# A change to a kernel

A Trainium2 kernel in raw Bass. Each change is traced through the code before it is run; then its result is given, and at the end why.

## The inputs

From the reference program:

~~~python
kernel_name = 'mk_vit_tower_d1_tok_img256_r4_9e0397'
~~~

The reference program's inputs, by name, type and shape:

~~~text
x: float32 [64, 128, 64, 3]
L0_tok_ln0_g: float32 [192]
L0_tok_ln0_b: float32 [192]
L0_tok_ln1_g: float32 [128]
L0_tok_ln1_b: float32 [128]
L0_tok_conv1_w: float32 [128, 128, 5, 3]
L0_tok_conv1_b: float32 [128]
L0_tok_conv2_w: float32 [128, 128, 5, 2]
L0_tok_conv2_b: float32 [128]
L0_tok_conv3_w: float32 [256, 128, 5, 2]
L0_tok_conv3_b: float32 [256]
L0_tok_out_w: float32 [128, 64]
L0_tok_out_b: float32 [64]
L0_attn_wqv_w: float32 [1536, 64]
L0_attn_wqv_b: float32 [1536]
L0_attn_wk: float32 [8, 64]
L0_attn_fanin_w: float32 [64, 64]
L0_attn_fanin_b: float32 [64]
L0_ffn_router_w: float32 [32, 64]
L0_ffn_router_b: float32 [32]
L0_ffn_W1: float32 [32, 64, 16]
L0_ffn_b1: float32 [32, 16]
L0_ffn_W2: float32 [32, 16, 64]
L0_ffn_b2: float32 [32, 64]
~~~

## The kernel

This version passes the check below. Parts that the changes do not touch are left out, as marked.

~~~python
from contextlib import ExitStack
import concourse.bass as bass
from concourse import mybir
F32 = mybir.dt.float32
BF16 = mybir.dt.bfloat16
ALU = mybir.AluOpType
ACT = mybir.ActivationFunctionType
AX = mybir.AxisListType
T = 128
J = 64
LAT = 64
HEADS = 8
HW = HEADS * LAT
E, HID = 32, 16
EPS = 1e-5
SB = 16
CHUNKS = T // SB
RING = 4
SLOTS = 2 * CHUNKS * HEADS
NOT_CHOSEN = -1e30
SHARED = [(2, 5), (1, 5), (2, 5), (1, 5), (2, 5), (1, 5), (2, 5), (0, 2, 4, 6)]
assert len(SHARED) == CHUNKS
A_BATCH = sum(len(x) for x in SHARED)
A_PAIR = 2 * A_BATCH
D_PAIR = SLOTS - A_PAIR
PLACES = 3
LEVELS = 6
def shared(slot):
    c, h = slot // HEADS % CHUNKS, slot % HEADS
    return h in SHARED[c]
D_BEFORE = [sum(not shared(x) for x in range(s)) for s in range(SLOTS + 1)]
A_BEFORE = [sum(shared(x) for x in range(s)) for s in range(SLOTS + 1)]
class Steps:
    def __init__(self, names):
        self.names = names.split()
    def after(self, n, name):
        return n * len(self.names) + (self.names.index(name) + 1)
TOK_PE = Steps("conv1 conv2 conv3 turn out")
TOK_ACT = Steps("relu1 relu2 relu3a relu3b turned")
LN = "stat{0}0 stat{0}1 wait{0} aggr{0}0 aggr{0}1 eps{0} "
LN_APPLY = "gain{0}0 gain{0}1 shift{0}0 shift{0}1 "
TOK_DVE = Steps("".join(LN.format(x) + LN_APPLY.format(x) for x in "abc") + LN.format("d") + "norm0 norm1 h")
TOK_POOL = Steps("rstda rstdb rstdc rstdd")
NORM_DVE = Steps("stat0 stat1 wait aggr0 aggr1 eps x0 x1")
NORM_POOL = Steps("rstd hx")
NORM_PE = Steps("turn")
NORM_ACT = Steps("turned0 turned")
HAND_ACT = Steps("xT hx")
K_POOL = Steps("k rest1 part3")
K_ACT = Steps("part1 part2 kTa kTb")
K_PE = Steps("kTa kTb")
Q_PE = Steps("q")
Q_ACT = Steps("qpart1 qpart2")
Q_DVE = Steps("qrest1")
Q_POOL = Steps("qpart3")
AT_PE = Steps("vf vb turna turnb pv")
AT_ACT = Steps("vf vb exp0 exp1 exp2 exp3 exp4 exp5 exp6 exp7 scale0 scale1 scale2 scale3 scale4 scale5 scale6 scale7 turneda turnedb tanh")
AT_DVE = Steps("den rden gate")
EX_PE = Steps("fan turn route turnoh hida hidb out back")
EX_DVE = Steps("h2 stat0 stat1 wait aggr0 aggr1 eps x0 x1 max eq rev max2 noh result")
EX_POOL = Steps("rstd")
EX_ACT = Steps("turned0 turned noh oh relua relub relu0 relu")
KQ_AT = dict(k=0, part1=11, rest1=12, part2=24, part3=25, kTa=44, kTb=46, q=12, qpart1=13, qrest1=14, qpart2=15, qpart3=16)
AT_AT = dict(vf=2, vb=4, exp=8, den=17, scale=18, turna=22, turnb=25, pv=28, tanh=36)
SECOND = 66
EX_AT = dict(fan=39, h2=40, rstd=41, x=50, turn=52, route=55, pick=56, turnoh=58, hida=61, hidb=63, out=66, back=72)
NORM_AT = dict(stat=20, rstd=21, x=32, turn=42, hx=45)
HAND_AT = dict(xT=34, hx=44)
TOK_AT = dict(a=2, conv1=14, b=31, conv2=42, c=54, conv3=65, d=87, turn=99, out=102, root=1, gap=9)
def vit_tower(nc, a, out):
    PAIRS = a["x"].shape[0] // 2
    x_v = a["x"].rearrange("b t f -> t b f")
    out_v = out.rearrange("b t w -> t b w")
    with ExitStack() as ctx:
        def sb(name, shape, dt=F32):
            return ctx.enter_context(nc.sbuf_tensor(name, shape, dt))
        def sem(name):
            return ctx.enter_context(nc.semaphore(name))
        ident = sb("ident", [T, T])
# ... lines 80 to 102 left out
        half = sb("half", [T, 2])
# ... lines 104 to 118 left out
        rstd = {k: sb("rstd" + k, [T, 2]) for k in "abcdne"}
# ... lines 120 to 125 left out
        k = sb("k", [T, HEADS, 2, 32])
        kparts = sb("kparts", [T, HEADS, 2, 3, 32], BF16)
        kT = sb("kT", [T, 2, HEADS, 2, T], BF16)
        qrest = sb("qrest", [T, HW])
        qparts = sb("qparts", [T, 2, 3, HW], BF16)
        flat = sb("flat", [T, RING, SB, HW], BF16)
        absd = sb("absd", [T, 2, 2, 2, SB, 32])
        S = sb("S", [T, 2, HEADS, T])
        P = sb("P", [T, HEADS, T])
        PT = sb("PT", [T, HEADS, T])
        den = sb("den", [T, HEADS])
        den1 = sb("den1", [T, HEADS])
        rden = sb("rden", [T, HEADS])
        v = sb("v", [T, 2, HW])
        th = sb("th", [T, T])
        gT = sb("gT", [T, 2, T])
        h2 = sb("h2", [T, 2, LAT])
        x2 = sb("x2", [T, 2, LAT])
        xa = sb("xa", [T, 2 * T])
        top = sb("top", [T, 2])
# ... lines 146 to 153 left out
        psU = ctx.enter_context(nc.psum_tensor("psU", [T, PLACES, 2, SB, 32], F32))
        psC = ctx.enter_context(nc.psum_tensor("psC", [T, 512], F32))
        psZ = ctx.enter_context(nc.psum_tensor("psZ", [T, 512], F32))
# ... lines 157 to 159 left out
        zeroed = sem("zeroed")
        x_in = sem("x_in")
        stored = sem("stored")
        flat_in = [sem(f"flat_in{n}") for n in range(RING)]
        d_made = sem("d_made")
        d_done = sem("d_done")
        a_made = sem("a_made")
        a_abs = sem("a_abs")
        a_tree = sem("a_tree")
        tok_pe, tok_act, tok_dve, tok_pool = (sem("tok_" + e) for e in ("pe", "act", "dve", "pool"))
        norm_pe, norm_act, norm_dve, norm_pool = (sem("norm_" + e) for e in ("pe", "act", "dve", "pool"))
        hand_act = sem("hand_act")
        keys_pe, keys_act, keys_pool = (sem("keys_" + e) for e in ("pe", "act", "pool"))
        queries_pe, queries_act, queries_dve, queries_pool = (sem("queries_" + e) for e in ("pe", "act", "dve", "pool"))
        at_pe, at_act, at_dve = (sem("at_" + e) for e in ("pe", "act", "dve"))
# ... lines 175 to 185 left out
        READY = 18
        LOADED = 16 * (len(weights) + len(parts_of))
# ... lines 188 to 204 left out
            def load_x(p):
                sp.wait_ge(tok_dve, TOK_DVE.after(p - 1, "gaina1"))
                sp.dma_start(xin[:, :, :], x_v[:, bass.ds(2 * p, 2), :]).then_inc(x_in, 16)
# ... lines 208 to 234 left out
        def _(pe):
            bank = [None]
            def take_bank(reader, value):
                if bank[0] is not None:
                    pe.wait_ge(*bank[0])
                bank[0] = (reader, value)
            def unit(i, slot):
                b, c, hd = slot // 64, slot // HEADS % CHUNKS, slot % HEADS
                if slot % 64 == 0:
                    pe.wait_ge(keys_act, K_ACT.after(2 * i + b, "kTb"))
                if hd == 0:
                    pe.wait_ge(flat_in[c % RING], 48 * (4 * i + (slot // HEADS) // RING + 1))
                if slot % 64 == 64 - RING * HEADS and not (isinstance(i, int) and 2 * i + b + 1 == 2 * PAIRS):
                    pe.wait_ge(queries_pool, Q_POOL.after(2 * i + b + 1, "qpart3"))
                if slot >= PLACES:
                    before, j = slot - PLACES, i
                else:
                    before, j = max(s for s in range(SLOTS) if s % PLACES == slot), i - 1
                if isinstance(j, int) and j < 0:
                    pass
                elif shared(before):
                    pe.wait_ge(a_abs, A_PAIR * j + A_BEFORE[before + 1])
                else:
                    pe.wait_ge(d_done, D_PAIR * j + D_BEFORE[before + 1])
                dst, made = psU[:, slot % PLACES], a_made if shared(slot) else d_made
                for hf in range(2):
                    lo = hd * LAT + hf * 32
                    mm = nc.tensor.matmul(dst[:, hf], kT[0:99, b, hd, hf, :],
                                          flat[0:99, c % RING, :, lo:lo + 32], start=True, stop=True)
                mm.then_inc(made, 1)
            def tok(p, slot):
                n = slot - TOK_AT["conv1"]
                if 0 <= n < 15:
                    dy, m = n // 3, n % 3
                    dx, o, w0, wn = ((1, 0, 0, 3), (0, 1, 0, 2), (2, 0, 1, 2))[m]
                    if n == 0:
                        pe.wait_ge(tok_dve, TOK_DVE.after(p, "shifta1"))
                        if not (isinstance(p, int) and p == 0):
                            pe.wait_ge(tok_dve, TOK_DVE.after(p - 1, "h"))
                    o_v = psC[:, 0:6 * J].rearrange("p (b j w) -> p b j w", b=2, w=3)
                    mm = nc.tensor.matmul(o_v[:, :, :, o:o + wn], w1[:, 3 * dy + dx, :],
                                          c1in[:, :, dy:dy + J, w0:w0 + wn], start=(n == 0), stop=(n == 14))
                    if n == 14:
                        mm.then_inc(tok_pe, 1)
                n = slot - TOK_AT["conv2"]
                if 0 <= n < 10:
                    if n == 0:
                        pe.wait_ge(tok_act, TOK_ACT.after(p, "relu1"))
                        pe.wait_ge(tok_dve, TOK_DVE.after(p, "shiftb1"))
                    dy, dx = n // 2, n % 2
                    mm = nc.tensor.matmul(psC[:, 0:4 * J].rearrange("p (b j w) -> p b j w", b=2, w=2),
                                          w2[:, n, :], c2in[:, :, dy:dy + J, dx:dx + 2],
                                          start=(n == 0), stop=(n == 9))
                    if n == 9:
                        mm.then_inc(tok_pe, 1)
                n = slot - TOK_AT["conv3"]
                if 0 <= n < 20:
                    if n == 0:
                        pe.wait_ge(tok_act, TOK_ACT.after(p, "relu2"))
                        pe.wait_ge(tok_dve, TOK_DVE.after(p, "shiftc1"))
                    hf, m = n // 10, n % 10
                    dy, dx = m // 2, m % 2
                    mm = nc.tensor.matmul(psC[:, hf * T:hf * T + T].rearrange("p (b j) -> p b j", b=2),
                                          w3[:, m, hf * T:hf * T + T], c3in[:, :, dy:dy + J, dx],
                                          start=(m == 0), stop=(m == 9))
                    if n == 19:
                        mm.then_inc(tok_pe, 1)
                if slot == TOK_AT["turn"]:
                    pe.wait_ge(tok_act, TOK_ACT.after(p, "relu3b"))
                    pe.wait_ge(tok_dve, TOK_DVE.after(p, "norm1"))
                    for b in range(2):
                        mm = nc.tensor.transpose(psC[:, b * T:b * T + T], resn[:, b, :], ident[:, :])
                    mm.then_inc(tok_pe, 1)
                if slot == TOK_AT["out"]:
                    pe.wait_ge(tok_act, TOK_ACT.after(p, "turned"))
                    for b in range(2):
                        mm = nc.tensor.matmul(psC[:, b * LAT:b * LAT + LAT], resT[:, b, :], wout[:, :],
                                              start=True, stop=True)
                    mm.then_inc(tok_pe, 1)
# ... lines 314 to 319 left out
            def kq(p, b, slot):
                g = 2 * p + b
                for n, name in enumerate(("kTa", "kTb")):
                    if slot == KQ_AT[name]:
                        take_bank(keys_act, K_ACT.after(g, name))
                        pe.wait_ge(keys_pool, K_POOL.after(g, "part3"))
                        for m in range(8):
                            mm = nc.tensor.transpose(
                                psZb[0:96, m * T:m * T + T],
                                kparts[:, 4 * n + m // 2, m % 2, :, :].rearrange("p a w -> p (a w)"), ident_b[:, :])
                        mm.then_inc(keys_pe, 1)
                if slot == KQ_AT["q"]:
                    take_bank(queries_dve, Q_DVE.after(g, "qrest1"))
                    pe.wait_ge(norm_act, NORM_ACT.after(p, "turned"))
                    nc.tensor.matmul(psZ[:, :], x1T[0:65, b * T:b * T + T], wqv[0:65, 0:HW],
                                     start=True, stop=True).then_inc(queries_pe, 1)
            def attend(p, b, slot):
                g = 2 * p + b
                for n, name in enumerate(("vf", "vb")):
                    if slot == AT_AT[name]:
                        take_bank(at_act, AT_ACT.after(g, name))
                        pe.wait_ge(hand_act, HAND_ACT.after(p, "xT"))
                        nc.tensor.matmul(psZ[:, :], x1T_late[0:65, b * T:b * T + T],
                                         wqv[0:65, (1 + n) * HW:(2 + n) * HW],
                                         start=True, stop=True).then_inc(at_pe, 1)
                for n, name in enumerate(("turna", "turnb")):
                    if slot == AT_AT[name]:
                        take_bank(at_act, AT_ACT.after(g, ("turneda", "turnedb")[n]))
                        pe.wait_ge(at_act, AT_ACT.after(g, ("scale3", "scale7")[n]))
                        for m in range(4):
                            mm = nc.tensor.transpose(psZ[:, m * T:m * T + T], P[:, 4 * n + m, :], ident[:, :])
                        mm.then_inc(at_pe, 1)
                n = slot - AT_AT["pv"]
                if 0 <= n < HEADS:
                    if n == 0:
                        take_bank(at_dve, AT_DVE.after(g, "gate"))
                        pe.wait_ge(at_act, AT_ACT.after(g, "turnedb"))
                    nc.tensor.matmul(psZ[0:LAT, 0:T], v[:, 1, n * LAT:n * LAT + LAT], P[:, n, :],
                                     start=(n == 0), stop=False)
                    mm = nc.tensor.matmul(psZ[0:LAT, 0:T], v[:, 0, n * LAT:n * LAT + LAT], PT[:, n, :],
                                          start=False, stop=(n == HEADS - 1))
                    if n == HEADS - 1:
                        mm.then_inc(at_pe, 1)
            def experts(p, slot):
                if slot == EX_AT["fan"]:
                    take_bank(ex_dve, EX_DVE.after(p, "h2"))
                    pe.wait_ge(at_dve, AT_DVE.after(2 * p + 1, "gate"))
                    for b in range(2):
                        mm = nc.tensor.matmul(psZ[:, b * LAT:b * LAT + LAT], gT[0:65, b, :], wfan[0:65, :],
                                              start=True, stop=True)
                    mm.then_inc(ex_pe, 1)
                if slot == EX_AT["turn"]:
                    take_bank(ex_act, EX_ACT.after(p, "turned"))
                    pe.wait_ge(ex_dve, EX_DVE.after(p, "x1"))
                    nc.tensor.transpose(psZ[:, 0:T], x2[:, :, :].rearrange("p b w -> p (b w)"),
                                        ident[:, :]).then_inc(ex_pe, 1)
                if slot == EX_AT["route"]:
                    take_bank(ex_dve, EX_DVE.after(p, "eq"))
                    for b in range(2):
                        mm = nc.tensor.matmul(psZ[:, b * E:b * E + E], xa[0:65, b * T:b * T + T], wroute[0:65, :],
                                              start=True, stop=True)
                    mm.then_inc(ex_pe, 1)
                if slot == EX_AT["turnoh"]:
                    take_bank(ex_act, EX_ACT.after(p, "oh"))
                    pe.wait_ge(ex_dve, EX_DVE.after(p, "noh"))
                    for b in range(2):
                        mm = nc.tensor.transpose(psZ[0:E, b * T:b * T + T], noh[:, b, :], ident[:, :])
                    mm.then_inc(ex_pe, 1)
                for n, name in enumerate(("hida", "hidb")):
                    if slot == EX_AT[name]:
                        take_bank(ex_act, EX_ACT.after(p, ("relua", "relub")[n]))
                        for m in range(2):
                            q = 2 * n + m
                            mm = nc.tensor.matmul(psZ[:, m * 256:m * 256 + 256], we1[:, q * T:q * T + T], xa[:, :],
                                                  start=True, stop=True)
                        mm.then_inc(ex_pe, 1)
                if slot == EX_AT["out"]:
                    take_bank(ex_act, EX_ACT.after(p, "relu"))
                    for q in range(4):
                        nc.tensor.matmul(psZ[0:LAT, 0:256], we2[:, q, :], hT[:, q, :], start=(q == 0), stop=False)
                    nc.tensor.matmul(psZ[0:LAT, 0:256], be2[:, :], ohT[:, :], start=False,
                                     stop=True).then_inc(ex_pe, 1)
                if slot == EX_AT["back"]:
                    take_bank(ex_dve, EX_DVE.after(p, "result"))
                    nc.tensor.transpose(psZ[:, 0:2 * LAT], fT[:, :], ident[:, :]).then_inc(ex_pe, 1)
            def prologue():
                pe.wait_ge(loaded, LOADED)
# ... lines 407 to 414 left out
                    tok(1, s)
            def iteration(i, late=True, tokens=True, ahead=True):
                if not isinstance(i, int) or i > 0:
                    if KQ_AT["kTb"] > AT_AT["pv"]:
                        bank[0] = (keys_act, K_ACT.after(2 * i, "kTb"))
                    else:
                        bank[0] = (at_dve, AT_DVE.after(2 * i - 2, "gate"))
                for s in range(SLOTS):
                    unit(i, s)
                    if late:
                        attend(i - 1, 1, s)
                    kq(i, 1, s)
                    if late:
# ... lines 428 to 435 left out
            def epilogue():
                for s in range(SLOTS):
                    attend(PAIRS - 1, 1, s)
                    experts(PAIRS - 1, s)
            program(pe, prologue, iteration, epilogue)
        @block.scalar
        def _(act):
            def unit(i, slot):
                if not shared(slot):
                    return
                n = A_BEFORE[slot]
                act.wait_ge(a_made, A_PAIR * i + n + 1)
                if n % 2 == 0 and not (isinstance(i, int) and i == 0 and n < 4):
                    act.wait_ge(a_tree, LEVELS * (A_BATCH * i + n // 2 - 1))
                nc.scalar.activation(absd[:, n // 2 % 2, n % 2], psU[:, slot % PLACES], ACT.Abs).then_inc(a_abs, 1)
            def tok(p, slot):
                if slot == TOK_AT["conv1"] + 15:
                    act.wait_ge(tok_pe, TOK_PE.after(p, "conv1"))
                    nc.scalar.activation(y1[:, :, :], psC[:, 0:6 * J].rearrange("p (b f) -> p b f", b=2), ACT.Relu,
                                         bias=b1[:, 0:1]).then_inc(tok_act, 1)
                if slot == TOK_AT["conv2"] + 10:
                    act.wait_ge(tok_pe, TOK_PE.after(p, "conv2"))
                    nc.scalar.activation(y2[:, :, :], psC[:, 0:4 * J].rearrange("p (b f) -> p b f", b=2), ACT.Relu,
                                         bias=b2[:, 0:1]).then_inc(tok_act, 1)
                if slot == TOK_AT["conv3"] + 20:
                    act.wait_ge(tok_pe, TOK_PE.after(p, "conv3"))
                    for hf in range(2):
                        nc.scalar.activation(res[:, :, hf * J:hf * J + J],
                                             psC[:, hf * T:hf * T + T].rearrange("p (b j) -> p b j", b=2), ACT.Relu,
                                             bias=b3[:, hf:hf + 1]).then_inc(tok_act, 1)
                if slot == TOK_AT["turn"] + 1:
                    act.wait_ge(tok_pe, TOK_PE.after(p, "turn"))
                    nc.scalar.activation(resT[:, :, :], psC[:, 0:2 * T].rearrange("p (b t) -> p b t", b=2),
                                         ACT.Identity, bias=ln1b_col[:, 0:1], scale=ln1g_col[:, 0:1])\
                        .then_inc(tok_act, 1)
            def norm(p, slot):
                if slot == NORM_AT["turn"] + 1:
                    act.wait_ge(norm_pe, NORM_PE.after(p, "turn"))
                    if not (isinstance(p, int) and p == 0):
                        act.wait_ge(hand_act, HAND_ACT.after(p - 1, "xT"))
                    for b in range(2):
                        nc.scalar.activation(x1T[0:LAT, b * T:b * T + T], psZ[b * LAT:b * LAT + LAT, 0:T],
                                             ACT.Copy).then_inc(norm_act, 1)
            def hand(p, slot):
                if slot == HAND_AT["xT"]:
# ... lines 481 to 489 left out
            def kq(p, b, slot):
# ... lines 491 to 497 left out
                for n, name in enumerate(("kTa", "kTb")):
                    if slot == KQ_AT[name] + 1:
                        act.wait_ge(keys_pe, K_PE.after(g, name))
                        if not (isinstance(p, int) and p == 0):
                            act.wait_ge(d_made, D_PAIR * (p - 1) + D_BEFORE[64 * (b + 1)])
                        nc.scalar.activation(kT[0:96, b, 4 * n:4 * n + 4, :, :].rearrange("p h a t -> p (h a t)"),
                                             psZb[0:96, 0:8 * T], ACT.Copy).then_inc(keys_act, 1)
                if slot == KQ_AT["qpart1"]:
                    act.wait_ge(queries_pe, Q_PE.after(g, "q"))
                    if not (isinstance(p, int) and p == 0):
                        act.wait_ge(flat_in[RING - 1], 48 * (4 * (p - 1) + 2 * b + 2))
                        act.wait_ge(flat_in[RING - 2], 48 * (4 * (p - 1) + 2 * b + 2))
                        act.wait_ge(flat_in[RING - 3], 48 * (4 * (p - 1) + 2 * b + 2))
                        act.wait_ge(flat_in[RING - 4], 48 * (4 * (p - 1) + 2 * b + 2))
                    nc.scalar.activation(qparts[:, b, 0, :], psZ[:, :], ACT.Copy).then_inc(queries_act, 1)
                if slot == KQ_AT["qpart2"]:
                    act.wait_ge(queries_dve, Q_DVE.after(g, "qrest1"))
                    nc.scalar.activation(qparts[:, b, 1, :], qrest[:, :], ACT.Copy).then_inc(queries_act, 1)
            def attend(p, b, slot):
                g = 2 * p + b
                for n, name in enumerate(("vf", "vb")):
                    if slot == AT_AT[name] + 1:
                        act.wait_ge(at_pe, AT_PE.after(g, name))
                        nc.scalar.activation(v[:, n, :], psZ[:, :], ACT.Copy).then_inc(at_act, 1)
                n = slot - AT_AT["exp"]
                if 0 <= n < HEADS:
                    if n == 0:
                        act.wait_ge(d_done, D_PAIR * p + D_BEFORE[64 * (b + 1)])
                        act.wait_ge(a_tree, LEVELS * (A_BATCH * p + A_BATCH // 2 * (b + 1)))
                    nc.scalar.activation(P[:, n, :], S[:, b, n, :], ACT.Exp, scale=-1.0 / 8.0,
                                         accum_out=den[:, n:n + 1]).then_inc(at_act, 1)
                n = slot - AT_AT["scale"]
                if 0 <= n < HEADS:
                    if n == 0:
                        act.wait_ge(at_dve, AT_DVE.after(g, "rden"))
                    nc.scalar.activation(P[:, n, :], P[:, n, :], ACT.Copy, scale=rden[:, n:n + 1]).then_inc(at_act, 1)
                for n, name in enumerate(("turna", "turnb")):
                    if slot == AT_AT[name] + 1:
                        act.wait_ge(at_pe, AT_PE.after(g, name))
                        nc.scalar.activation(PT[:, 4 * n:4 * n + 4, :].rearrange("p h t -> p (h t)"), psZ[:, :],
                                             ACT.Copy).then_inc(at_act, 1)
                if slot == AT_AT["tanh"]:
                    act.wait_ge(at_pe, AT_PE.after(g, "pv"))
                    if not (isinstance(g, int) and g == 0):
                        act.wait_ge(at_dve, AT_DVE.after(g - 1, "gate"))
                    nc.scalar.activation(th[0:LAT, :], psZ[0:LAT, 0:T], ACT.Tanh, scale=0.851).then_inc(at_act, 1)
            def experts(p, slot):
                if slot == EX_AT["turn"] + 1:
                    act.wait_ge(ex_pe, EX_PE.after(p, "turn"))
                    for b in range(2):
                        nc.scalar.activation(xa[0:LAT, b * T:b * T + T], psZ[b * LAT:b * LAT + LAT, 0:T],
                                             ACT.Copy).then_inc(ex_act, 1)
                if slot == EX_AT["turnoh"] + 1:
                    act.wait_ge(ex_pe, EX_PE.after(p, "turnoh"))
                    nc.scalar.activation(xa[96:128, :], psZ[0:E, 0:2 * T], ACT.Copy).then_inc(ex_act, 1)
                    nc.scalar.activation(ohT[0:E, :], psZ[0:E, 0:2 * T], ACT.Identity, bias=one[0:E, 0:1],
                                         scale=-1.0).then_inc(ex_act, 1)
                for n, name in enumerate(("hida", "hidb")):
                    if slot == EX_AT[name] + 1:
                        act.wait_ge(ex_pe, EX_PE.after(p, name))
                        nc.scalar.activation(hT[:, 2 * n:2 * n + 2, :].rearrange("p a t -> p (a t)"), psZ[:, :],
                                             ACT.Relu).then_inc(ex_act, 1)
                if slot == EX_AT["out"] + 1:
                    act.wait_ge(ex_pe, EX_PE.after(p, "out"))
                    for b in range(2):
                        nc.scalar.activation(fT[b * LAT:b * LAT + LAT, :], psZ[0:LAT, b * T:b * T + T],
                                             ACT.Relu).then_inc(ex_act, 1)
# ... lines 565 to 597 left out
        def _(dve):
            def unit(i, slot):
                if shared(slot):
                    return
                b, c, hd = slot // 64, slot // HEADS % CHUNKS, slot % HEADS
                n = D_BEFORE[slot]
                if slot % 64 == 0 and not (isinstance(i, int) and i == 0):
                    dve.wait_ge(at_act, AT_ACT.after(2 * i + b - 2, "exp7"))
                dve.wait_ge(d_made, D_PAIR * i + n + 1)
                nc.vector.tensor_reduce(S[:, b, hd, SB * c:SB * c + SB],
                                        psU[:, slot % PLACES].rearrange("p a s w -> p s a w"), AX.XY, ALU.add,
                                        apply_absolute_value=True).then_inc(d_done, 1)
            def stats(x, name, sm, after):
                for b in range(2):
                    nc.vector.bn_stats(st[name][:, b, :], x[:, b, :]).then_inc(sm, 1)
                dve.wait_ge(sm, after("stat1"))
                nc.vector.memset(spare[:, :], 0.0).then_inc(sm, 1)
                for b in range(2):
                    nc.vector.bn_aggr(mv[name][:, b, :], st[name][:, b, :]).then_inc(sm, 1)
                dve.wait_ge(sm, after("aggr1"))
                nc.vector.tensor_scalar_add(ve[name][:, :], mv[name][:, :, 1], EPS).then_inc(sm, 1)
            def affine(x, name, g, bb, dst, n, p):
                for b in range(2):
                    nc.vector.scalar_tensor_tensor(lt[:, b, 0:n], x[:, b, :], mv[name][:, b, 0:1], g[:, :],
                                                   ALU.subtract, ALU.mult).then_inc(tok_dve, 1)
                dve.wait_ge(tok_pool, TOK_POOL.after(p, "rstd" + name))
                for b in range(2):
                    dve.wait_ge(tok_dve, TOK_DVE.after(p, f"gain{name}{b}"))
                    nc.vector.scalar_tensor_tensor(dst[:, b, 2:2 + J, :].rearrange("p j w -> p (j w)"),
                                                   lt[:, b, 0:n], rstd[name][:, b:b + 1], bb[:, :],
                                                   ALU.mult, ALU.add).then_inc(tok_dve, 1)
            def tok(p, slot):
                def after(name):
                    return lambda s: TOK_DVE.after(p, s[:-1] + name + s[-1])
                if slot == TOK_AT["a"]:
                    dve.wait_ge(x_in, 16 * (p + 1))
                    if not (isinstance(p, int) and p == 0):
                        dve.wait_ge(tok_dve, TOK_DVE.after(p - 1, "h"))
                    stats(xin, "a", tok_dve, after("a"))
                if slot == TOK_AT["a"] + TOK_AT["gap"]:
                    affine(xin, "a", ln0g, ln0b, c1in, 3 * J, p)
                if slot == TOK_AT["b"]:
                    dve.wait_ge(tok_act, TOK_ACT.after(p, "relu1"))
                    stats(y1, "b", tok_dve, after("b"))
                if slot == TOK_AT["b"] + TOK_AT["gap"]:
                    affine(y1, "b", ln0g, ln0b, c2in, 3 * J, p)
                if slot == TOK_AT["c"]:
                    dve.wait_ge(tok_act, TOK_ACT.after(p, "relu2"))
                    stats(y2, "c", tok_dve, after("c"))
                if slot == TOK_AT["c"] + TOK_AT["gap"]:
                    affine(y2, "c", ln1g, ln1b, c3in, 2 * J, p)
                if slot == TOK_AT["d"]:
                    dve.wait_ge(tok_act, TOK_ACT.after(p, "relu3b"))
                    stats(res, "d", tok_dve, after("d"))
                if slot == TOK_AT["d"] + TOK_AT["gap"]:
                    dve.wait_ge(tok_pool, TOK_POOL.after(p, "rstdd"))
                    for b in range(2):
                        nc.vector.tensor_scalar(resn[:, b, :], res[:, b, :], mv["d"][:, b, 0:1], rstd["d"][:, b:b + 1],
                                                ALU.subtract, ALU.mult).then_inc(tok_dve, 1)
                if slot == TOK_AT["out"] + 1:
                    dve.wait_ge(tok_pe, TOK_PE.after(p, "out"))
                    if not (isinstance(p, int) and p == 0):
                        dve.wait_ge(norm_pool, NORM_POOL.after(p - 1, "hx"))
                    nc.vector.tensor_tensor(h[:, :, :], psC[:, 0:2 * LAT].rearrange("p (b w) -> p b w", b=2),
                                            bout[:, :, :], ALU.add).then_inc(tok_dve, 1)
# ... lines 663 to 681 left out
            def attend(p, b, slot):
                g = 2 * p + b
                if slot == AT_AT["den"]:
                    dve.wait_ge(at_act, AT_ACT.after(g, "exp7"))
                    nc.vector.tensor_scalar_add(den1[:, :], den[:, :], 1.0).then_inc(at_dve, 1)
                    dve.wait_ge(at_dve, AT_DVE.after(g, "den"))
                    nc.vector.reciprocal(rden[:, :], den1[:, :]).then_inc(at_dve, 1)
                if slot == AT_AT["tanh"] + 1:
                    dve.wait_ge(at_act, AT_ACT.after(g, "tanh"))
                    nc.vector.scalar_tensor_tensor(gT[0:LAT, b, :], th[0:LAT, :], 1.0, psZ[0:LAT, 0:T],
                                                   ALU.add, ALU.mult).then_inc(at_dve, 1)
            def experts(p, slot):
                def done(name):
                    return EX_DVE.after(p, name)
                zr = psZ[:, 0:2 * E].rearrange("p (b e) -> p b e", b=2)
                zl = psZ[:, 0:2 * LAT].rearrange("p (b w) -> p b w", b=2)
                if slot == EX_AT["h2"]:
                    dve.wait_ge(ex_pe, EX_PE.after(p, "fan"))
                    dve.wait_ge(hand_act, HAND_ACT.after(p, "hx"))
                    nc.vector.scalar_tensor_tensor(h2[:, :, :], zl, 0.5, hx_late[:, :, :],
                                                   ALU.mult, ALU.add).then_inc(ex_dve, 1)
                    dve.wait_ge(ex_dve, done("h2"))
                    stats(h2, "e", ex_dve, done)
                if slot == EX_AT["x"]:
                    dve.wait_ge(ex_pool, EX_POOL.after(p, "rstd"))
                    for b in range(2):
                        nc.vector.tensor_scalar(x2[:, b, :], h2[:, b, :], mv["e"][:, b, 0:1], rstd["e"][:, b:b + 1],
                                                ALU.subtract, ALU.mult).then_inc(ex_dve, 1)
                if slot == EX_AT["pick"]:
                    dve.wait_ge(ex_pe, EX_PE.after(p, "route"))
                    nc.vector.tensor_reduce(top[:, :], zr, AX.X, ALU.max).then_inc(ex_dve, 1)
                    dve.wait_ge(ex_dve, done("max"))
                    nc.vector.tensor_tensor(eq[:, :, :], zr, top[:, :].unsqueeze(2).broadcast_to([T, 2, E]),
                                            ALU.is_ge).then_inc(ex_dve, 1)
                    dve.wait_ge(ex_dve, done("eq"))
                    nc.vector.tensor_tensor(rev[:, :, :], eq[:, :, :], rank[:, :, :], ALU.mult).then_inc(ex_dve, 1)
                    dve.wait_ge(ex_dve, done("rev"))
                    nc.vector.tensor_reduce(top2[:, :], rev[:, :, :], AX.X, ALU.max).then_inc(ex_dve, 1)
                    dve.wait_ge(ex_dve, done("max2"))
                    nc.vector.tensor_tensor(noh[:, :, :], rev[:, :, :], top2[:, :].unsqueeze(2).broadcast_to([T, 2, E]),
                                            ALU.is_lt).then_inc(ex_dve, 1)
                if slot == EX_AT["back"] + 1:
                    dve.wait_ge(ex_pe, EX_PE.after(p, "back"))
                    if not (isinstance(p, int) and p == 0):
                        dve.wait_ge(stored, 16 * p)
                    nc.vector.tensor_tensor(result[:, :, :], zl, h2[:, :, :], ALU.add).then_inc(ex_dve, 1)
# ... lines 728 to 779 left out
        def _(pool):
            def unit(i, slot):
                if not shared(slot) or A_BEFORE[slot] % 2 == 0:
                    return
                b, c, hd = slot // 64, slot // HEADS % CHUNKS, slot % HEADS
                n = A_BEFORE[slot]
                heads = SHARED[c]
                first = heads[heads.index(hd) - 1]
                buf = n // 2 % 2
                base = LEVELS * (A_BATCH * i + n // 2)
                pool.wait_ge(a_abs, A_PAIR * i + n + 1)
                t = absd[:, buf]
                lo, hi = (t[:, :, m].rearrange("p u s w -> p u (s w)") for m in range(2))
                nc.gpsimd.tensor_tensor(lo, lo, hi, ALU.add).then_inc(a_tree, 1)
                w = 32
                for level in range(1, LEVELS):
                    w //= 2
                    lo, hi = t[:, :, 0, :, 0:w], t[:, :, 0, :, w:2 * w]
                    dst = lo
                    if level == LEVELS - 1:
                        dst = S[:, b, first:hd + 1:hd - first, SB * c:SB * c + SB].unsqueeze(3)
                        if slot % 64 < 8 and not (isinstance(i, int) and i == 0):
                            pool.wait_ge(at_act, AT_ACT.after(2 * i + b - 2, "exp7"))
                    pool.wait_ge(a_tree, base + level)
                    nc.gpsimd.tensor_tensor(dst, lo, hi, ALU.add).then_inc(a_tree, 1)
            def root(name, dve_sem, value, pool_sem):
                pool.wait_ge(dve_sem, value)
                nc.gpsimd.tensor_tensor(rstd[name][:, :], ve[name][:, :], half[:, :], ALU.pow).then_inc(pool_sem, 1)
            def tok(p, slot):
                for name in "abcd":
                    if slot == TOK_AT[name] + TOK_AT["root"]:
                        root(name, tok_dve, TOK_DVE.after(p, "eps" + name), tok_pool)
# ... lines 812 to 840 left out
            def experts(p, slot):
                if slot == EX_AT["rstd"]:
                    root("e", ex_dve, EX_DVE.after(p, "eps"), ex_pool)
# ... lines 844 to 875 left out
    def rows(v, *shape):
        return np.broadcast_to(np.reshape(v, (1,) + shape), (T,) + shape)
    def taps(w):
        w = np.transpose(w, (1, 2, 3, 0))
        return w.reshape(w.shape[0], -1, w.shape[3])
    def with_bias(w, b):
        return np.concatenate([w, np.reshape(b, (1, -1))], axis=0)
# ... lines 883 to 906 left out
def kernel(**inputs):
# ... lines 908 to 912 left out
    aps = {name: nc.dram_tensor("in_" + name, v.shape, mb.dt.from_np(v.dtype), kind="ExternalInput").ap()
           for name, v in arrays.items()}
    out = nc.dram_tensor("out_h", (arrays["x"].shape[0], T, LAT), F32, kind="ExternalOutput").ap()
# ... lines 916 to 919 left out
~~~

## The check

Each version is built for the chip and then run in the instruction-level simulator with its race detector on. The run must end, and the outputs must be finite and agree with the reference within bounds. A version can fail by a data race, a semaphore race, a deadlock, NaN or inf, wrong values, a read of memory that it has not written, or a refusal by the build. The simulator fills memory that was never written with NaN and refuses most reads of bytes that still belong to an earlier tile.

## Change 1, to the kernel above

~~~diff
--- before.py
+++ after.py
@@ -18,18 +18,25 @@
 RING = 4
 SLOTS = 2 * CHUNKS * HEADS
 NOT_CHOSEN = -1e30
-SHARED = [(2, 5), (1, 5), (2, 5), (1, 5), (2, 5), (1, 5), (2, 5), (0, 2, 4, 6)]
-assert len(SHARED) == CHUNKS
-A_BATCH = sum(len(x) for x in SHARED)
-A_PAIR = 2 * A_BATCH
+SHARED = 2 * [(2, 5), (1, 5), (2, 5), (1, 5), (2, 5), (1, 5), (2, 5), (0, 2, 4, 6)]
+assert len(SHARED) == 2 * CHUNKS and all(len(x) % 2 == 0 and HEADS - 1 not in x for x in SHARED)
+A_PAIR = sum(len(x) for x in SHARED)
+TREES = A_PAIR // 2
 D_PAIR = SLOTS - A_PAIR
+SPLIT = 2 * CHUNKS * [(0, 4, 7)]
+PART = 6
 PLACES = 3
+GROUPS = 3
+assert TREES % GROUPS == 0
 LEVELS = 6
 def shared(slot):
-    c, h = slot // HEADS % CHUNKS, slot % HEADS
-    return h in SHARED[c]
+    return slot % HEADS in SHARED[slot // HEADS]
+def split(slot):
+    return slot % HEADS in SPLIT[slot // HEADS] and not shared(slot)
 D_BEFORE = [sum(not shared(x) for x in range(s)) for s in range(SLOTS + 1)]
 A_BEFORE = [sum(shared(x) for x in range(s)) for s in range(SLOTS + 1)]
+C_BEFORE = [PART * sum(split(x) for x in range(s)) for s in range(SLOTS + 1)]
+C_PAIR = C_BEFORE[SLOTS]
 class Steps:
     def __init__(self, names):
         self.names = names.split()
@@ -54,19 +61,21 @@
 Q_DVE = Steps("qrest1")
 Q_POOL = Steps("qpart3")
 AT_PE = Steps("vf vb turna turnb pv")
-AT_ACT = Steps("vf vb exp0 exp1 exp2 exp3 exp4 exp5 exp6 exp7 scale0 scale1 scale2 scale3 scale4 scale5 scale6 scale7 turneda turnedb tanh")
-AT_DVE = Steps("den rden gate")
+AT_ACT = Steps("vf vb exp0 exp1 exp2 exp3 exp4 exp5 exp6 exp7 scale0 scale1 scale2 scale3 scale4 scale5 scale6 scale7 turneda turnedb half tanh")
+AT_DVE = Steps("den rden sum gate")
 EX_PE = Steps("fan turn route turnoh hida hidb out back")
 EX_DVE = Steps("h2 stat0 stat1 wait aggr0 aggr1 eps x0 x1 max eq rev max2 noh result")
 EX_POOL = Steps("rstd")
 EX_ACT = Steps("turned0 turned noh oh relua relub relu0 relu")
+def spread(slot, at, length, count):
+    return [n for n in range(count) if at + n * length // count == slot]
 KQ_AT = dict(k=0, part1=11, rest1=12, part2=24, part3=25, kTa=44, kTb=46, q=12, qpart1=13, qrest1=14, qpart2=15, qpart3=16)
-AT_AT = dict(vf=2, vb=4, exp=8, den=17, scale=18, turna=22, turnb=25, pv=28, tanh=36)
+AT_AT = dict(vf=2, vb=4, exp=8, exp_len=8, den=17, scale=18, scale_len=8, turna=22, turnb=25, pv=28, pv_len=8, half=36, sum=37, tanh=39, gate=41)
 SECOND = 66
-EX_AT = dict(fan=39, h2=40, rstd=41, x=50, turn=52, route=55, pick=56, turnoh=58, hida=61, hidb=63, out=66, back=72)
+EX_AT = dict(fan=43, h2=44, rstd=45, x=50, turn=52, route=55, pick=56, turnoh=58, hida=61, hidb=63, out=66, back=72)
 NORM_AT = dict(stat=20, rstd=21, x=32, turn=42, hx=45)
 HAND_AT = dict(xT=34, hx=44)
-TOK_AT = dict(a=2, conv1=14, b=31, conv2=42, c=54, conv3=65, d=87, turn=99, out=102, root=1, gap=9)
+TOK_AT = dict(a=2, conv1=14, len1=15, b=31, conv2=42, len2=10, c=54, conv3=65, len3=20, d=87, turn=99, out=102, root=1, gap=9)
 def vit_tower(nc, a, out):
     PAIRS = a["x"].shape[0] // 2
     x_v = a["x"].rearrange("b t f -> t b f")
@@ -129,14 +138,16 @@
         qrest = sb("qrest", [T, HW])
         qparts = sb("qparts", [T, 2, 3, HW], BF16)
         flat = sb("flat", [T, RING, SB, HW], BF16)
-        absd = sb("absd", [T, 2, 2, 2, SB, 32])
+        absd = sb("absd", [T, GROUPS, 2, 2, SB, 32])
+        unread = sb("unread", [T, 2, 32], BF16)
         S = sb("S", [T, 2, HEADS, T])
-        P = sb("P", [T, HEADS, T])
-        PT = sb("PT", [T, HEADS, T])
+        P = sb("P", [T, HEADS, 2, T])
         den = sb("den", [T, HEADS])
         den1 = sb("den1", [T, HEADS])
         rden = sb("rden", [T, HEADS])
-        v = sb("v", [T, 2, HW])
+        v = sb("v", [T, HEADS, 2, LAT])
+        o_half = sb("o_half", [T, T])
+        o = sb("o", [T, T])
         th = sb("th", [T, T])
         gT = sb("gT", [T, 2, T])
         h2 = sb("h2", [T, 2, LAT])
@@ -163,6 +174,7 @@
         flat_in = [sem(f"flat_in{n}") for n in range(RING)]
         d_made = sem("d_made")
         d_done = sem("d_done")
+        c_done = sem("c_done")
         a_made = sem("a_made")
         a_abs = sem("a_abs")
         a_tree = sem("a_tree")
@@ -256,6 +268,8 @@
                     pe.wait_ge(a_abs, A_PAIR * j + A_BEFORE[before + 1])
                 else:
                     pe.wait_ge(d_done, D_PAIR * j + D_BEFORE[before + 1])
+                    if split(before):
+                        pe.wait_ge(c_done, C_PAIR * j + C_BEFORE[before + 1])
                 dst, made = psU[:, slot % PLACES], a_made if shared(slot) else d_made
                 for hf in range(2):
                     lo = hd * LAT + hf * 32
@@ -263,8 +277,7 @@
                                           flat[0:99, c % RING, :, lo:lo + 32], start=True, stop=True)
                 mm.then_inc(made, 1)
             def tok(p, slot):
-                n = slot - TOK_AT["conv1"]
-                if 0 <= n < 15:
+                for n in spread(slot, TOK_AT["conv1"], TOK_AT["len1"], 15):
                     dy, m = n // 3, n % 3
                     dx, o, w0, wn = ((1, 0, 0, 3), (0, 1, 0, 2), (2, 0, 1, 2))[m]
                     if n == 0:
@@ -276,8 +289,7 @@
                                           c1in[:, :, dy:dy + J, w0:w0 + wn], start=(n == 0), stop=(n == 14))
                     if n == 14:
                         mm.then_inc(tok_pe, 1)
-                n = slot - TOK_AT["conv2"]
-                if 0 <= n < 10:
+                for n in spread(slot, TOK_AT["conv2"], TOK_AT["len2"], 10):
                     if n == 0:
                         pe.wait_ge(tok_act, TOK_ACT.after(p, "relu1"))
                         pe.wait_ge(tok_dve, TOK_DVE.after(p, "shiftb1"))
@@ -287,8 +299,7 @@
                                           start=(n == 0), stop=(n == 9))
                     if n == 9:
                         mm.then_inc(tok_pe, 1)
-                n = slot - TOK_AT["conv3"]
-                if 0 <= n < 20:
+                for n in spread(slot, TOK_AT["conv3"], TOK_AT["len3"], 20):
                     if n == 0:
                         pe.wait_ge(tok_act, TOK_ACT.after(p, "relu2"))
                         pe.wait_ge(tok_dve, TOK_DVE.after(p, "shiftc1"))
@@ -347,17 +358,15 @@
                         take_bank(at_act, AT_ACT.after(g, ("turneda", "turnedb")[n]))
                         pe.wait_ge(at_act, AT_ACT.after(g, ("scale3", "scale7")[n]))
                         for m in range(4):
-                            mm = nc.tensor.transpose(psZ[:, m * T:m * T + T], P[:, 4 * n + m, :], ident[:, :])
+                            mm = nc.tensor.transpose(psZ[:, m * T:m * T + T], P[:, 4 * n + m, 0, :], ident[:, :])
                         mm.then_inc(at_pe, 1)
-                n = slot - AT_AT["pv"]
-                if 0 <= n < HEADS:
+                for n in spread(slot, AT_AT["pv"], AT_AT["pv_len"], HEADS):
                     if n == 0:
-                        take_bank(at_dve, AT_DVE.after(g, "gate"))
+                        take_bank(at_dve, AT_DVE.after(g, "sum"))
                         pe.wait_ge(at_act, AT_ACT.after(g, "turnedb"))
-                    nc.tensor.matmul(psZ[0:LAT, 0:T], v[:, 1, n * LAT:n * LAT + LAT], P[:, n, :],
-                                     start=(n == 0), stop=False)
-                    mm = nc.tensor.matmul(psZ[0:LAT, 0:T], v[:, 0, n * LAT:n * LAT + LAT], PT[:, n, :],
-                                          start=False, stop=(n == HEADS - 1))
+                    mm = nc.tensor.matmul(psZ[:, 0:2 * T], v[:, n, :, :].rearrange("p a w -> p (a w)"),
+                                          P[:, n, :, :].rearrange("p a t -> p (a t)"),
+                                          start=(n == 0), stop=(n == HEADS - 1))
                     if n == HEADS - 1:
                         mm.then_inc(at_pe, 1)
             def experts(p, slot):
@@ -418,7 +427,7 @@
                     if KQ_AT["kTb"] > AT_AT["pv"]:
                         bank[0] = (keys_act, K_ACT.after(2 * i, "kTb"))
                     else:
-                        bank[0] = (at_dve, AT_DVE.after(2 * i - 2, "gate"))
+                        bank[0] = (at_dve, AT_DVE.after(2 * i - 2, "sum"))
                 for s in range(SLOTS):
                     unit(i, s)
                     if late:
@@ -441,23 +450,30 @@
         @block.scalar
         def _(act):
             def unit(i, slot):
+                if split(slot):
+                    b, c, hd = slot // 64, slot // HEADS % CHUNKS, slot % HEADS
+                    act.wait_ge(d_made, D_PAIR * i + D_BEFORE[slot + 1])
+                    for s in range(PART):
+                        q = SB * c + s
+                        nc.scalar.activation(unread[:, :, :], psU[:, slot % PLACES, :, s, :], ACT.Abs,
+                                             accum_out=S[:, b, hd, q:q + 1]).then_inc(c_done, 1)
                 if not shared(slot):
                     return
                 n = A_BEFORE[slot]
                 act.wait_ge(a_made, A_PAIR * i + n + 1)
-                if n % 2 == 0 and not (isinstance(i, int) and i == 0 and n < 4):
-                    act.wait_ge(a_tree, LEVELS * (A_BATCH * i + n // 2 - 1))
-                nc.scalar.activation(absd[:, n // 2 % 2, n % 2], psU[:, slot % PLACES], ACT.Abs).then_inc(a_abs, 1)
+                if n % 2 == 0 and not (isinstance(i, int) and i == 0 and n < 2 * GROUPS):
+                    act.wait_ge(a_tree, LEVELS * (TREES * i + n // 2 - (GROUPS - 1)))
+                nc.scalar.activation(absd[:, n // 2 % GROUPS, n % 2], psU[:, slot % PLACES], ACT.Abs).then_inc(a_abs, 1)
             def tok(p, slot):
-                if slot == TOK_AT["conv1"] + 15:
+                if slot == TOK_AT["conv1"] + TOK_AT["len1"]:
                     act.wait_ge(tok_pe, TOK_PE.after(p, "conv1"))
                     nc.scalar.activation(y1[:, :, :], psC[:, 0:6 * J].rearrange("p (b f) -> p b f", b=2), ACT.Relu,
                                          bias=b1[:, 0:1]).then_inc(tok_act, 1)
-                if slot == TOK_AT["conv2"] + 10:
+                if slot == TOK_AT["conv2"] + TOK_AT["len2"]:
                     act.wait_ge(tok_pe, TOK_PE.after(p, "conv2"))
                     nc.scalar.activation(y2[:, :, :], psC[:, 0:4 * J].rearrange("p (b f) -> p b f", b=2), ACT.Relu,
                                          bias=b2[:, 0:1]).then_inc(tok_act, 1)
-                if slot == TOK_AT["conv3"] + 20:
+                if slot == TOK_AT["conv3"] + TOK_AT["len3"]:
                     act.wait_ge(tok_pe, TOK_PE.after(p, "conv3"))
                     for hf in range(2):
                         nc.scalar.activation(res[:, :, hf * J:hf * J + J],
@@ -518,29 +534,32 @@
                 for n, name in enumerate(("vf", "vb")):
                     if slot == AT_AT[name] + 1:
                         act.wait_ge(at_pe, AT_PE.after(g, name))
-                        nc.scalar.activation(v[:, n, :], psZ[:, :], ACT.Copy).then_inc(at_act, 1)
-                n = slot - AT_AT["exp"]
-                if 0 <= n < HEADS:
+                        nc.scalar.activation(v[:, :, 1 - n, :], psZ[:, :].rearrange("p (h w) -> p h w", h=HEADS),
+                                             ACT.Copy).then_inc(at_act, 1)
+                for n in spread(slot, AT_AT["exp"], AT_AT["exp_len"], HEADS):
                     if n == 0:
                         act.wait_ge(d_done, D_PAIR * p + D_BEFORE[64 * (b + 1)])
-                        act.wait_ge(a_tree, LEVELS * (A_BATCH * p + A_BATCH // 2 * (b + 1)))
-                    nc.scalar.activation(P[:, n, :], S[:, b, n, :], ACT.Exp, scale=-1.0 / 8.0,
+                        act.wait_ge(a_tree, LEVELS * (TREES * p + A_BEFORE[64 * (b + 1)] // 2))
+                        act.wait_ge(c_done, C_PAIR * p + C_BEFORE[64 * (b + 1)])
+                    nc.scalar.activation(P[:, n, 0, :], S[:, b, n, :], ACT.Exp, scale=-1.0 / 8.0,
                                          accum_out=den[:, n:n + 1]).then_inc(at_act, 1)
-                n = slot - AT_AT["scale"]
-                if 0 <= n < HEADS:
+                for n in spread(slot, AT_AT["scale"], AT_AT["scale_len"], HEADS):
                     if n == 0:
                         act.wait_ge(at_dve, AT_DVE.after(g, "rden"))
-                    nc.scalar.activation(P[:, n, :], P[:, n, :], ACT.Copy, scale=rden[:, n:n + 1]).then_inc(at_act, 1)
+                    nc.scalar.activation(P[:, n, 0, :], P[:, n, 0, :], ACT.Copy, scale=rden[:, n:n + 1]).then_inc(at_act, 1)
                 for n, name in enumerate(("turna", "turnb")):
                     if slot == AT_AT[name] + 1:
                         act.wait_ge(at_pe, AT_PE.after(g, name))
-                        nc.scalar.activation(PT[:, 4 * n:4 * n + 4, :].rearrange("p h t -> p (h t)"), psZ[:, :],
-                                             ACT.Copy).then_inc(at_act, 1)
-                if slot == AT_AT["tanh"]:
+                        nc.scalar.activation(P[:, 4 * n:4 * n + 4, 1, :],
+                                             psZ[:, :].rearrange("p (h t) -> p h t", h=4), ACT.Copy).then_inc(at_act, 1)
+                if slot == AT_AT["half"]:
                     act.wait_ge(at_pe, AT_PE.after(g, "pv"))
                     if not (isinstance(g, int) and g == 0):
-                        act.wait_ge(at_dve, AT_DVE.after(g - 1, "gate"))
-                    nc.scalar.activation(th[0:LAT, :], psZ[0:LAT, 0:T], ACT.Tanh, scale=0.851).then_inc(at_act, 1)
+                        act.wait_ge(at_dve, AT_DVE.after(g - 1, "sum"))
+                    nc.scalar.activation(o_half[0:LAT, :], psZ[LAT:2 * LAT, T:2 * T], ACT.Copy).then_inc(at_act, 1)
+                if slot == AT_AT["tanh"]:
+                    act.wait_ge(at_dve, AT_DVE.after(g, "sum"))
+                    nc.scalar.activation(th[0:LAT, :], o[0:LAT, :], ACT.Tanh, scale=0.851).then_inc(at_act, 1)
             def experts(p, slot):
                 if slot == EX_AT["turn"] + 1:
                     act.wait_ge(ex_pe, EX_PE.after(p, "turn"))
@@ -604,8 +623,9 @@
                 if slot % 64 == 0 and not (isinstance(i, int) and i == 0):
                     dve.wait_ge(at_act, AT_ACT.after(2 * i + b - 2, "exp7"))
                 dve.wait_ge(d_made, D_PAIR * i + n + 1)
-                nc.vector.tensor_reduce(S[:, b, hd, SB * c:SB * c + SB],
-                                        psU[:, slot % PLACES].rearrange("p a s w -> p s a w"), AX.XY, ALU.add,
+                lo = PART if split(slot) else 0
+                nc.vector.tensor_reduce(S[:, b, hd, SB * c + lo:SB * c + SB],
+                                        psU[:, slot % PLACES, :, lo:, :].rearrange("p a s w -> p s a w"), AX.XY, ALU.add,
                                         apply_absolute_value=True).then_inc(d_done, 1)
             def stats(x, name, sm, after):
                 for b in range(2):
@@ -686,9 +706,15 @@
                     nc.vector.tensor_scalar_add(den1[:, :], den[:, :], 1.0).then_inc(at_dve, 1)
                     dve.wait_ge(at_dve, AT_DVE.after(g, "den"))
                     nc.vector.reciprocal(rden[:, :], den1[:, :]).then_inc(at_dve, 1)
-                if slot == AT_AT["tanh"] + 1:
+                if slot == AT_AT["sum"]:
+                    dve.wait_ge(at_act, AT_ACT.after(g, "half"))
+                    if not (isinstance(g, int) and g == 0):
+                        dve.wait_ge(at_dve, AT_DVE.after(g - 1, "gate"))
+                    nc.vector.tensor_tensor(o[0:LAT, :], psZ[0:LAT, 0:T], o_half[0:LAT, :], ALU.add)\
+                        .then_inc(at_dve, 1)
+                if slot == AT_AT["gate"]:
                     dve.wait_ge(at_act, AT_ACT.after(g, "tanh"))
-                    nc.vector.scalar_tensor_tensor(gT[0:LAT, b, :], th[0:LAT, :], 1.0, psZ[0:LAT, 0:T],
+                    nc.vector.scalar_tensor_tensor(gT[0:LAT, b, :], th[0:LAT, :], 1.0, o[0:LAT, :],
                                                    ALU.add, ALU.mult).then_inc(at_dve, 1)
             def experts(p, slot):
                 def done(name):
@@ -783,10 +809,10 @@
                     return
                 b, c, hd = slot // 64, slot // HEADS % CHUNKS, slot % HEADS
                 n = A_BEFORE[slot]
-                heads = SHARED[c]
+                heads = SHARED[slot // HEADS]
                 first = heads[heads.index(hd) - 1]
-                buf = n // 2 % 2
-                base = LEVELS * (A_BATCH * i + n // 2)
+                buf = n // 2 % GROUPS
+                base = LEVELS * (TREES * i + n // 2)
                 pool.wait_ge(a_abs, A_PAIR * i + n + 1)
                 t = absd[:, buf]
                 lo, hi = (t[:, :, m].rearrange("p u s w -> p u (s w)") for m in range(2))
~~~

### Trace

1. Hunks in order.
- Constants: SHARED doubled, TREES, SPLIT, PART=6, GROUPS=3, C_BEFORE, C_PAIR.
- Steps: "half" added to AT_ACT, "sum" to AT_DVE; `spread`; AT_AT, EX_AT, TOK_AT slots.
- Buffers: absd has three groups; new unread, o_half, o; PT merged into P; v reshaped.
- New semaphore c_done.
- PE unit: extra c_done wait before a psU place is reused.
- PE tok: loops through `spread`.
- PE attend: one pv matmul per head into `psZ[:, 0:2 * T]`; bank released by "sum".
- PE iteration: else branch renamed.
- ACT unit: six Abs reads of psU with accum_out into S; a_tree wait rewritten.
- ACT tok and attend: v and P indexing, c_done wait, half, tanh.
- DVE unit: reduce over `lo:`. DVE attend: sum, gate.
- Pool unit: heads, buf, base.

2. Constants. One batch has 7×2+4 = 18 shared slots, so A_PAIR = 36, TREES = 18, 18 % 3 = 0, D_PAIR = 92. Head 7 is in no tuple, and both asserts hold. Split slots: heads 0, 4, 7 in chunks 0–6 (21) and head 7 in chunk 7 (1), 22 per batch; C_PAIR = 6×44 = 264. `spread` with length equal to count gives at + n, the old slots. A_BATCH is replaced at all its printed uses; iteration, hand, prologue and epilogue are partly left out.

3. Space. Per partition: absd +8192 B, unread +128, o_half and o +1024, P unchanged against P plus PT (8192), v unchanged. The total cannot be formed, since lines 80–125 are left out.

4. Layout of psU. Shape [T, 3, 2, 16, 32] fp32: a place is 1024 fp32 = 4 KiB. Each hf half is 512 fp32 = 2 KiB, one bank, the output of one matmul. Sample row s sits in both halves, at bytes 128·s to 128·s+127 of each. All 128 partitions, hence all four quadrants, are used.

5. The split slot: are the two readers of a place ordered? ACT:
`act.wait_ge(d_made, D_PAIR * i + D_BEFORE[slot + 1])`, then reads `psU[:, slot % PLACES, :, s, :]` for s = 0..5.
DVE:
`dve.wait_ge(d_made, D_PAIR * i + n + 1)`, then reads `psU[:, slot % PLACES, :, lo:, :]` with lo = 6.
- Slot 0, i = 0: head 0, not in (2, 5), split. ACT waits d_made ≥ 1; DVE waits d_made ≥ 1. Place 0.
- Slot 4: D_BEFORE[5] = 4 (slots 0, 1, 3, 4); DVE n+1 = 3+1 = 4. Place 1.
- Slot 64: D_BEFORE[65] = 47 on both engines. Place 1.
- Slot 127: 92 on both engines. Place 1.

One increment, `mm.then_inc(made, 1)`, releases both. ACT reads bytes 0–767 of each half, DVE bytes 768–2047 of the same halves: disjoint columns of the same two banks and quadrants. The DVE unit has no c_done wait. Its only other wait is at_act "exp7" of batch 2i+b−2, at slot%64 == 0, an event of the previous iteration. The ACT split block has no d_done wait; the d_done wait at exp0 covers `D_BEFORE[64 * (b + 1)]` of the batch already finished. PE's c_done and d_done waits come three slots later and order only the next write. The Trainium skill, PSUM — Partial Sum Buffer, states that a ScalarE read and a VectorE read of one bank and quadrant collide, also on disjoint columns, and that the guard goes by bank, not address. Before the change each place had one reader, ACT for shared slots and DVE for the rest. This is an unordered PSUM bank conflict, first at slot 0 of iteration 0 and 44 times per pair.

6. Neighbours on ACT. The six activations all write `unread[:, :, :]` with no wait between them, and successive split slots repeat it. Whether same-engine writes to the same bytes complete in order, the Trainium skill does not say beyond calling the ScalarE queue FIFO; this is a second possible race of the same letter. The accum_out targets `S[:, b, hd, q:q + 1]` are fp32 [128, 1], columns 16c..16c+5; DVE writes 16c+6..16c+15. Together they cover the 16 columns. Input PSUM fp32, output SBUF bf16: legal for ScalarE.

7. c_done counts. PE at slot 3 (before = 0, split) waits c_done ≥ C_BEFORE[1] = 6. At slot 1 of iteration i, before = 127, j = i−1: 264(i−1)+264. At slots 0 and 2, before = 126 and 125: 126 is head 6 of chunk 7, shared; 125 is head 5, neither. exp0 waits 264p+132 for b = 0 and 264p+264 for b = 1, increments from earlier ACT instructions. Only ACT increments c_done; every value is reachable.

8. absd ring. ACT at n = 6 writes group 0 again and waits a_tree ≥ 6×(3−2) = 6, tree 0 finished. At i = 1, n = 0: 6×(18−2) = 96, trees 0..15 finished, and tree 15 last used group 0. At n = 34: group 17 % 3 = 2, wait 6×15 covers tree 14. Pool's `buf = n // 2 % GROUPS` matches. The exp wait gives 6×(18p+9) and 6×(18p+18), as before. The ring is ordered.

9. pv values. lhsT is [128, 128] with columns 0:64 = v[.,0] = vb (`1 - n` for n = 1) and 64:128 = vf. rhs is [P | PT], 256 columns, within one bank. Block rows 0:64, columns 0:T is vbᵀP; block rows 64:128, columns T:2T is vfᵀPT. Their sum equals the old accumulation. `start=(n == 0)` covers all four quadrants.

10. psZ after pv. ACT half waits at_pe "pv" and reads `psZ[LAT:2 * LAT, T:2 * T]`; DVE sum waits at_act "half", then reads `psZ[0:LAT, 0:T]`. The next `take_bank` waits at_dve "sum", which follows half. tanh and gate read o in SBUF only. sum has one PSUM input, and gate's two SBUF inputs start at partition 0. Both orders on this bank are closed by printed waits.

11. o, o_half, th. o_half is rewritten after "sum" of g−1; o after "gate" of g−1, which followed tanh of g−1. th(g) is written after sum(g), which waited gate(g−1). Each is written on rows 0:64 before its read. P half 1 is written at turned after at_pe "turna"/"turnb", and pv waits "turnedb". P half 0 of the next batch follows vf(g+1), whose bank chain follows pv(g). Emission order on ACT is half 36, tanh 39, matching AT_ACT; on DVE sum 37, gate 41.

12. Moved expert slots. fan at 43 waits "gate" (DVE slot 41); h2 at 44, root at 45, x at 50. Norm turn at 42 and kTa at 44 also take psZ; kTa at 44 is emitted after fan at 43, so its `take_bank` waits ex_dve "h2", emitted on DVE at 44 after that slot's unit, whose matmul PE issued before kq. No cycle appears in the printed lines; the slot offsets in iteration are left out.

13. Weighing. Counts, values and the psZ chain hold. The fault in step 5 rests on printed lines, has no ordering on any schedule, and is met at the first unit of the first iteration, before any output exists. The repeated writes to unread are a lesser candidate at the same place. A refusal for space cannot be shown. The forecast is a data race, a PSUM bank conflict on psU between ScalarE and VectorE reads.

Verdict before the run: it fails with a data race (chance of passing: 17 in 100).

### Result

The version failed with a data race.

~~~text
PsumBankConflict: PSUM bank conflict (core 0): Activation READ(psU) and the earlier DVE READ(psU) both use PSUM bank 0, partitions 0-31, and nothing orders them: the earlier instruction is DVE instruction #107 and engine Activation is only synchronized with DVE instructions through #105.
Prior Instruction I-6152 : DVE TensorReduce wait:S[d_made]>=1 out=[dt.float32@S_set+6:[[2048, 128], [1, 10]]] in=[dt.float32@psU_set+192:[[3072, 128], [32, 10], [512, 2], [1, 32]]] op=AluOpType.add axis=AxisListType.XY apply_absolute_value=True  update:S[d_done]++1
Current Instruction I-3519 : ACT Activation wait:S[d_made]>=1 out=[dt.bfloat16@unread_set:[[64, 128], [1, 64]], dt.float32@S_set:[[2048, 128], [1, 1]]] in=[dt.float32@psU_set:[[3072, 128], [512, 2], [1, 32]], 0, 1, 0] func=ActivationFunctionType.Abs  update:S[c_done]++1
~~~

## Why change 1 failed

Another version passed the same check. Against the failing version:

~~~diff
--- before.py
+++ after.py
@@ -24,7 +24,7 @@
 TREES = A_PAIR // 2
 D_PAIR = SLOTS - A_PAIR
 SPLIT = 2 * CHUNKS * [(0, 4, 7)]
-PART = 6
+PART = SB // 2
 PLACES = 3
 GROUPS = 3
 assert TREES % GROUPS == 0
@@ -139,7 +139,7 @@
         qparts = sb("qparts", [T, 2, 3, HW], BF16)
         flat = sb("flat", [T, RING, SB, HW], BF16)
         absd = sb("absd", [T, GROUPS, 2, 2, SB, 32])
-        unread = sb("unread", [T, 2, 32], BF16)
+        unread = sb("unread", [T, PART, 2, 32], BF16)
         S = sb("S", [T, 2, HEADS, T])
         P = sb("P", [T, HEADS, 2, T])
         den = sb("den", [T, HEADS])
@@ -273,6 +273,12 @@
                 dst, made = psU[:, slot % PLACES], a_made if shared(slot) else d_made
                 for hf in range(2):
                     lo = hd * LAT + hf * 32
+                    if split(slot):
+                        for m in range(2):
+                            mm = nc.tensor.matmul(
+                                dst[:, m].rearrange("p (s a) w -> p s a w", a=2)[:, :, hf, :], kT[0:99, b, hd, hf, :],
+                                flat[0:99, c % RING, m * PART:m * PART + PART, lo:lo + 32], start=True, stop=True)
+                        continue
                     mm = nc.tensor.matmul(dst[:, hf], kT[0:99, b, hd, hf, :],
                                           flat[0:99, c % RING, :, lo:lo + 32], start=True, stop=True)
                 mm.then_inc(made, 1)
@@ -453,9 +459,11 @@
                 if split(slot):
                     b, c, hd = slot // 64, slot // HEADS % CHUNKS, slot % HEADS
                     act.wait_ge(d_made, D_PAIR * i + D_BEFORE[slot + 1])
+                    if C_BEFORE[slot] > 0 or not isinstance(i, int) or i > 0:
+                        act.wait_ge(c_done, C_PAIR * i + C_BEFORE[slot])
                     for s in range(PART):
                         q = SB * c + s
-                        nc.scalar.activation(unread[:, :, :], psU[:, slot % PLACES, :, s, :], ACT.Abs,
+                        nc.scalar.activation(unread[:, s, :, :], psU[:, slot % PLACES, 0, 2 * s:2 * s + 2, :], ACT.Abs,
                                              accum_out=S[:, b, hd, q:q + 1]).then_inc(c_done, 1)
                 if not shared(slot):
                     return
@@ -623,10 +631,13 @@
                 if slot % 64 == 0 and not (isinstance(i, int) and i == 0):
                     dve.wait_ge(at_act, AT_ACT.after(2 * i + b - 2, "exp7"))
                 dve.wait_ge(d_made, D_PAIR * i + n + 1)
-                lo = PART if split(slot) else 0
-                nc.vector.tensor_reduce(S[:, b, hd, SB * c + lo:SB * c + SB],
-                                        psU[:, slot % PLACES, :, lo:, :].rearrange("p a s w -> p s a w"), AX.XY, ALU.add,
-                                        apply_absolute_value=True).then_inc(d_done, 1)
+                if split(slot):
+                    dst = S[:, b, hd, SB * c + PART:SB * c + SB]
+                    src, axes = psU[:, slot % PLACES, 1].rearrange("p (s a) w -> p s (a w)", a=2), AX.X
+                else:
+                    dst = S[:, b, hd, SB * c:SB * c + SB]
+                    src, axes = psU[:, slot % PLACES].rearrange("p a s w -> p s a w"), AX.XY
+                nc.vector.tensor_reduce(dst, src, axes, ALU.add, apply_absolute_value=True).then_inc(d_done, 1)
             def stats(x, name, sm, after):
                 for b in range(2):
                     nc.vector.bn_stats(st[name][:, b, :], x[:, b, :]).then_inc(sm, 1)
~~~

In a split slot two engines read one place of `psU`, both released by `mm.then_inc(made, 1)`. At slot 0, I-6152 (DVE) and I-3519 (ACT) each wait only for `d_made>=1`. ACT reads `psU[:, slot % PLACES, :, s, :]` for s = 0..5, and DVE reads `psU[:, slot % PLACES, :, lo:, :]` from element 6×32 = 192, the message's `+192`. Each half is 512 fp32, one bank, and both patterns carry `[512, 2]`, so both touch both banks. The new `c_done` wait on PE orders only the next write. Before the change `shared(slot)` gave each place one reader.

The deciding rule is in the Trainium skill, PSUM — Partial Sum Buffer: two engines must not access one bank and quadrant at once, even as two readers of disjoint columns. The message agrees.

The repair cures it by layout. With `PART = SB // 2`, PE writes samples 0–7 of both halves to `dst[:, 0]` and samples 8–15 to `dst[:, 1]`. ACT then reads `psU[:, slot % PLACES, 0, 2 * s:2 * s + 2, :]` and DVE reads `psU[:, slot % PLACES, 1]`, one bank each.

By that page a chip would be harmed: overlapping readers raise `PSUM_COLLISION` (status 1004) and mostly get wrong data (not run on a chip).

The trace in hindsight. Step 5 decided it, and the message confirms slot 0, `d_made>=1` and the offset 192 (768 bytes). Step 5 is false in "an event of the previous iteration": for b = 1 the batch is 2i−1, handled by `attend(i - 1, 1, s)` in iteration i. The finding is unaffected. The other counts recompute. Step 6's repeated writes to `unread` are absent from the passing version, which uses `unread[:, s, :, :]` and a `c_done` wait; whether they alone fail is not run. Step 3's open space total is settled, since the build accepted the kernel. Step 12 rested on left-out slot offsets.

To carry over. When the reading of one matmul result in PSUM is split between ScalarE and VectorE, map each engine's access pattern to banks and quadrants. Disjoint columns of one bank and quadrant still need a wait between the two readers, or a layout in which the two share no bank and quadrant, such as one that gives each its own bank.
